# A change to a kernel

A Trainium2 kernel in Tile for eight cores. Each change is traced through the code before it is run; then its result is given, and at the end why.

## The inputs

From the reference program:

~~~python
kernel_name = 'mk_xattn_ffn_d1_seqx_r8_828e6c'
~~~

The reference program's inputs, by name, type and shape, before any split over the cores:

~~~text
x: bfloat16 [64, 128, 128]
ctx_768: bfloat16 [64, 77, 96]
L0_xattn_q_w: bfloat16 [128, 128]
L0_xattn_q_b: bfloat16 [128]
L0_xattn_kv_w: bfloat16 [96, 256]
L0_xattn_kv_b: bfloat16 [256]
L0_xattn_proj_w: bfloat16 [128, 128]
L0_xattn_proj_b: bfloat16 [128]
L0_ffn_gamma: bfloat16 [128]
L0_ffn_beta: bfloat16 [128]
L0_ffn_router_w: bfloat16 [8, 128]
L0_ffn_W1: bfloat16 [8, 128, 512]
L0_ffn_W2: bfloat16 [8, 512, 128]
~~~

## The kernel

This version passes the check below.

~~~python
import numpy as np
import ml_dtypes
from concourse import mybir, bass
from concourse.libnrt import PhysicalAddress, logical_to_physical_core_id
from concourse.kernels.custom_comms.operand import get_peer_info
SH = ("core_a", "core_b", "hbm")
def input_shard_spec():
    return {"x": (SH, None, None), "ctx_768": (SH, None, None)}
def route_to_rank0(arm, rank):
    base = arm.logical - arm.logical % 8
    src, dst = (PhysicalAddress.from_phys(logical_to_physical_core_id(base + r, arm.node_id_4, trn_type="TRN2"),
                                          node_id=arm.node_id_4) for r in (rank, 0))
    return get_peer_info(src, dst)
def kernel(tc, ins, outs):
    nc = tc.nc
    bf = mybir.dt.bfloat16
    f32 = mybir.dt.float32
    AF = mybir.ActivationFunctionType
    OP = mybir.AluOpType
    AX = mybir.AxisListType
    x, ctx = ins["x"], ins["ctx_768"]
    out = outs[0]
    B, N, D, M, C, H, E, F = 8, 128, 128, 77, 96, 16, 8, 512
    scale = 8.0 ** -0.5
    mk_d = nc.inline_tensor(np.eye(128).astype(ml_dtypes.bfloat16))
    mf_d = nc.inline_tensor(np.eye(128, dtype=np.float32))
    from contextlib import ExitStack
    with ExitStack() as st:
        cp = st.enter_context(tc.sbuf_pool(name="cp", bufs=1))
        wk = st.enter_context(tc.sbuf_pool(name="wk", bufs=2))
        ps = st.enter_context(tc.psum_pool(name="ps", bufs=1))
        ET = mybir.EngineType
        st.enter_context(tc.manual_schedule(engines={ET.PE, ET.Activation, ET.DVE, ET.Pool, ET.SP}))
        def pA(name):
            return ps.tile([128, 2, 512], f32, name=name, tag="A", bufs=3)
        def pS(name, tag, dt=f32):
            return ps.tile([128, 512 if dt == f32 else 1024], dt, name=name, tag=tag, bufs=1)
        xs = cp.tile([128, B, D], bf, name="xs")
        cs = cp.tile([M, B, C], bf, name="cs")
        qw = cp.tile([D, D], bf, name="qw")
        kvw = cp.tile([C + 1, 2 * D], bf, name="kvw")
        cols = cp.tile([128, 3], bf, name="cols")
        idb = cp.tile([128, 128], bf, name="idb")[:]
        idf = cp.tile([128, 128], f32, name="idf")[:]
        qbr = cp.tile([1, D], bf, name="qbr")
        pb = cp.tile([128, D], bf, name="pb")
        pw = cp.tile([D, D], bf, name="pw")
        rw = cp.tile([E, D], bf, name="rw")
        w1 = cp.tile([D, E, F], bf, name="w1")
        w2 = cp.tile([128, E, 4, D], bf, name="w2")
        xr = x[:, :, :].rearrange("b n d -> n b d")
        cr = ctx[:, :, :].rearrange("b m c -> m b c")
        w1r = ins["L0_ffn_W1"][:, :, :].rearrange("e d f -> d e f")
        w2r = ins["L0_ffn_W2"][:, :, :].rearrange("e (c f) d -> f e c d", f=128)
        nc.sync.dma_start(out=xs[:, 0:1], in_=xr[:, 0:1])
        nc.scalar.dma_start(out=cs[:, 0:2], in_=cr[:, 0:2])
        nc.sync.dma_start(out=idb, in_=mk_d[:, :])
        nc.scalar.dma_start(out=kvw[0:C], in_=ins["L0_xattn_kv_w"][:, :])
        nc.sync.dma_start(out=qw[:], in_=ins["L0_xattn_q_w"][:, :])
        nc.gpsimd.dma_start(out=kvw[C:C + 1], in_=ins["L0_xattn_kv_b"][:].unsqueeze(0))
        nc.sync.dma_start(out=xs[:, 1:2], in_=xr[:, 1:2])
        nc.sync.dma_start(out=cs[:, 2:8], in_=cr[:, 2:8])
        nc.sync.dma_start(out=xs[:, 2:4], in_=xr[:, 2:4])
        nc.gpsimd.dma_start(out=qbr[:], in_=ins["L0_xattn_q_b"][:].unsqueeze(0))
        nc.sync.dma_start(out=xs[:, 4:8], in_=xr[:, 4:8])
        nc.sync.dma_start(out=idf, in_=mf_d[:, :])
        nc.sync.dma_start(out=pw[:], in_=ins["L0_xattn_proj_w"][:, :])
        nc.sync.dma_start(out=pb[:], in_=ins["L0_xattn_proj_b"][:].unsqueeze(0).to_broadcast([128, D]))
        nc.sync.dma_start(out=cols[:, 1:2], in_=ins["L0_ffn_gamma"][:].unsqueeze(1))
        nc.sync.dma_start(out=cols[:, 2:3], in_=ins["L0_ffn_beta"][:].unsqueeze(1))
        nc.sync.dma_start(out=rw[:], in_=ins["L0_ffn_router_w"][:, :])
        for e0 in range(0, E, 4):
            nc.sync.dma_start(out=w1[:, e0:e0 + 4], in_=w1r[:, e0:e0 + 4])
            for e in range(e0, e0 + 4):
                nc.sync.dma_start(out=w2[:, e], in_=w2r[:, e])
        every = nc.dram_tensor("every", [8, B, N, D], bf)
        zt = cp.tile([128, 1, 1024], bf, name="zt")
        nc.gpsimd.memset(zt[:], 0.0)
        nc.sync.dma_start(out=every[:, :, :, :].flatten().rearrange("(p c f) -> p c f", p=128, f=1024),
                          in_=zt[:].to_broadcast([128, 8, 1024]))
        nh = cp.tile([128, 8], f32, name="nh")
        nc.gpsimd.memset(nh[:], -0.5)
        dummy = cp.tile([128, 1], f32, name="dummy")
        nc.scalar.activation(dummy[:], nh[:, 0:1], AF.Exp)
        mx = cp.tile([128, 3, 2, 4, 2, 16], bf, name="mx")
        qwp = cp.tile([D, 2, 4, 2, 16], bf, name="qwp")
        qbp = cp.tile([1, 2, 4, 2, 16], bf, name="qbp")
        one = cp.tile([1, 1], bf, name="one")
        ctxT = cp.tile([C + 1, B * M], bf, name="ctxT")
        v9 = cp.tile([M, B, H, 9], bf, name="v9")
        qbs = cp.tile([128, 2], f32, name="qbs")
        colf = cp.tile([128, 2], f32, name="colf")
        gam, bet = colf[:, 0:1], colf[:, 1:2]
        rwT = cp.tile([D, E], bf, name="rwT")
        xb = cp.tile([128, B, D], f32, name="xb")
        st1 = cp.tile([128, B, 6], f32, name="st1")
        mv1 = cp.tile([128, B, 2], f32, name="mv1")
        r1 = cp.tile([128, B], f32, name="r1")
        xn = cp.tile([128, B, D], bf, name="xn")
        xnT = cp.tile([D, B * N], bf, name="xnT")
        qT = cp.tile([128, 2, B * N], bf, name="qT")
        kb = cp.tile([128, B, 4, M], bf, name="kb")
        kwm = cp.tile([C + 1, 4, D], bf, name="kwm")
        nc.vector.memset(kwm[:], 0.0)
        for j in range(2):
            nc.vector.memset(kwm[C:C + 1].rearrange("c (s j) (g k) -> c s j g k", j=2, k=32)[:, :, j, :, 16 * j + 8], 1.0)
        nc.vector.memset(ctxT[C:C + 1, :], 1.0)
        nc.vector.memset(qwp[:], 0.0)
        nc.vector.memset(qbp[:], 0.0)
        nc.vector.memset(one[:], 1.0)
        nc.vector.memset(v9[:, :, :, 8:9], 1.0)
        nc.vector.memset(mx[:], 0.0)
        def q_pad(dst, src, eng):
            for k in range(2):
                eng.tensor_copy(dst[:, k, :, :, 0:8], src[:].rearrange("d (g s j k) -> d s g j k", g=4, s=2, j=2)[:, k])
        def kwm_build():
            for j in range(4):
                src = kvw[:, 0:D].rearrange("c (g k) -> c g k", g=4)[:, :, 8 * j:8 * j + 8]
                dst = kwm[:, j].rearrange("c (g k) -> c g k", g=4)[:, :, 16 * (j % 2):16 * (j % 2) + 8]
                nc.scalar.copy(dst, src)
        def ln_stats(b0, b1):
            for b in range(b0, b1):
                nc.vector.bn_stats(st1[:, b], xs[:, b])
            for b in range(b0, b1):
                nc.vector.bn_aggr(mv1[:, b], st1[:, b])
            nc.vector.tensor_scalar(r1[:, b0:b1], mv1[:, b0:b1, 1], 1e-5, None, op0=OP.add)
            nc.gpsimd.tensor_tensor(r1[:, b0:b1], r1[:, b0:b1], nh[:, 0:b1 - b0], op=OP.pow)
        def ln_apply(b0, b1, eng):
            for b in range(b0, b1):
                eng.tensor_scalar(xn[:, b], xs[:, b], mv1[:, b, 0:1], r1[:, b:b + 1], op0=OP.subtract, op1=OP.mult)
        def q_t(b0, b1, tag):
            tp = pS("tp", tag, bf)
            for b in range(b0, b1):
                nc.tensor.transpose(tp[:, (b - b0) * 128:(b - b0 + 1) * 128], xn[:, b], idb)
            nc.scalar.copy(xnT[:, b0 * 128:b1 * 128], tp[:, 0:(b1 - b0) * 128])
        def q_bias(tag):
            qbt = pS("qbt", tag)
            for k in range(2):
                nc.tensor.matmul(qbt[:, k:k + 1], lhsT=qbp[:, k].rearrange("o g j k -> o (g j k)"), rhs=one[:], start=True, stop=True)
            nc.vector.tensor_scalar(qbs[:], qbt[:, 0:2], scale, None, op0=OP.mult)
        def q_mm(b0, b1, tag):
            w = (b1 - b0) * 128
            if tag == "A":
                o = [pA("qp")[:, 0, 0:w], pS("qp", "M")[:, 0:w]]
            else:
                t = pS("qp", tag)
                o = [t[:, k * w:(k + 1) * w] for k in range(2)]
            for k in range(2):
                nc.tensor.matmul(o[k], lhsT=qwp[:, k].rearrange("d g j k -> d (g j k)"), rhs=xnT[:, b0 * 128:b1 * 128], start=True, stop=True)
            for k in range(2):
                dst = qT[:, k, b0 * 128:b1 * 128]
                if tag == "A" and k == 1:
                    nc.vector.tensor_scalar(dst, o[k], scale, qbs[:, k:k + 1], op0=OP.mult, op1=OP.add)
                else:
                    nc.scalar.activation(dst, o[k], AF.Identity, bias=qbs[:, k:k + 1], scale=scale)
        def c_t(b0, b1, tag, copy):
            ctp = pS("ctp", tag, bf)
            for b in range(b0, b1):
                nc.tensor.transpose(ctp[0:C, (b - b0) * 78:(b - b0) * 78 + M], cs[:, b], idb[0:M, 0:M])
            copy(ctxT[0:C, b0 * M:b1 * M].rearrange("c (b m) -> c b m", m=M),
                 ctp[0:C, 0:78 * (b1 - b0)].rearrange("c (b m) -> c b m", m=78)[:, :, 0:M])
        def k_mm(b0, b1, copy, js):
            w = (b1 - b0) * M
            for j0 in js:
                kp = pA("kp")
                for j in range(2):
                    nc.tensor.matmul(kp[:, j, 0:w], lhsT=kwm[:, j0 + j], rhs=ctxT[:, b0 * M:b1 * M], start=True, stop=True)
                copy(kb[:, b0:b1, j0:j0 + 2].rearrange("p b j m -> p j b m"), kp[:, :, 0:w].rearrange("p j (b m) -> p j b m", m=M))
        def k_mm1(b0, b1, j, tag, copy):
            w = (b1 - b0) * M
            kp = pS("kp1", tag)
            nc.tensor.matmul(kp[:, 0:w], lhsT=kwm[:, j], rhs=ctxT[:, b0 * M:b1 * M], start=True, stop=True)
            copy(kb[:, b0:b1, j], kp[:, 0:w].rearrange("p (b m) -> p b m", m=M))
        def v_mm(b0, b1, tag, with_rw=False):
            vp = pS("vp", tag)
            if with_rw:
                nc.tensor.matmul(vp[:, 384:384 + E], lhsT=rw[:], rhs=idb[0:E, 0:E], start=True, stop=True)
            for b in range(b0, b1):
                nc.tensor.matmul(vp[0:M, (b - b0) * 128:(b - b0 + 1) * 128], lhsT=ctxT[:, b * M:(b + 1) * M],
                                 rhs=kvw[:, D:2 * D], start=True, stop=True)
            nc.scalar.copy(v9[:, b0:b1, :, 0:8], vp[0:M, 0:(b1 - b0) * 128].rearrange("m (b h d) -> m b h d", h=H, d=8))
            if with_rw:
                nc.scalar.copy(rwT[:], vp[:, 384:384 + E])
        x1 = cp.tile([128, B, D], f32, name="x1")
        st2 = cp.tile([128, B, 6], f32, name="st2")
        mv2 = cp.tile([128, B, 2], f32, name="mv2")
        va = cp.tile([128, 4, 2, 2], f32, name="va")
        ra = cp.tile([128, 4, 2, 2], f32, name="ra")
        zs = cp.tile([128, B, D], f32, name="zs")
        mr = cp.tile([128, 4, 2], f32, name="mr")
        res = cp.tile([128, B, D], f32, name="res")
        nbf = cp.tile([D, B * N], bf, name="nbf")
        lg = cp.tile([128, B, E], f32, name="lg")
        S_of, nm_of, P_of, O_of, on_of, ot_of, nf_of = {}, {}, {}, {}, {}, {}, {}
        def s_mm(b, u):
            S = pA("S")
            S_of[b, u] = S
            for k in range(2):
                for gg in range(2):
                    g = 2 * u + gg
                    nc.tensor.matmul(S[:, gg, k * 2 * M:(k + 1) * 2 * M], lhsT=qT[32 * g:32 * g + 32, k, b * 128:(b + 1) * 128],
                                     rhs=kb[32 * g:32 * g + 32, b, 2 * k:2 * k + 2].rearrange("p j m -> p (j m)"), start=True, stop=True)
        def s_max(b, u):
            S = S_of[b, u]
            nc.vector.tensor_reduce(mx[:, b % 3, :, 2 * u:2 * u + 2, :, 8].rearrange("p s g j -> p g s j"), S[:, :, 0:4 * M].rearrange("p g (s j m) -> p g s j m", s=2, m=M),
                                    op=OP.max, axis=AX.X, negate=True)
        def nm_t(b):
            S = S_of[b, 1]
            for k in range(2):
                nc.tensor.matmul(S[:, k, 320:448], lhsT=mx[:, b % 3, k].rearrange("p g j k -> p (g j k)"), rhs=idb,
                                 start=True, stop=True)
        def nm_add(b):
            qa = wk.tile([128, 2, 128], bf, name="qa")
            nc.vector.tensor_tensor(qa[:], S_of[b, 1][:, :, 320:448], qT[:, :, b * 128:(b + 1) * 128], op=OP.add)
            nm_of[b] = qa
        def t_mm(b, u):
            T = pA("T")
            qa = nm_of[b]
            for j in range(4):
                for gg in range(2):
                    g = 2 * u + gg
                    nc.tensor.matmul(T[0:M, gg, j * 128:(j + 1) * 128], lhsT=kb[32 * g:32 * g + 32, b, j],
                                     rhs=qa[32 * g:32 * g + 32, j // 2], start=True, stop=True)
            P = wk.tile([M, 2, 512], bf, name="P", bufs=3)
            nc.scalar.activation(P[:], T[0:M], AF.Exp)
            P_of[b, u] = P
        def pv(b, u):
            if b % 2 == 0 and u == 0:
                O_of[b // 2] = pS("O", "O")
            O, P = O_of[b // 2], P_of[b, u]
            for gg in range(2):
                for j in range(4):
                    h = (2 * u + gg) * 4 + j
                    c0 = (b % 2) * 144 + h * 9
                    nc.tensor.matmul(O[:, c0:c0 + 9], lhsT=P[:, gg, j * 128:(j + 1) * 128], rhs=v9[:, b, h],
                                     start=True, stop=True)
        def norm(p):
            Ov = O_of[p][:, 0:288].rearrange("p (h d) -> p h d", d=9)
            rec = wk.tile([128, 2 * H, 1], f32, name="rec")
            nc.vector.reciprocal(rec[:], Ov[:, :, 8:9])
            on = wk.tile([128, 2 * H, 8], bf, name="on")
            nc.vector.tensor_tensor(on[:], Ov[:, :, 0:8], rec[:].to_broadcast([128, 2 * H, 8]), op=OP.mult)
            on_of[p] = on
        def o_t(p, z_of=None, tag="M", defer=False):
            tl = pS("otp", tag)
            if z_of is not None:
                z_mm(z_of, tl, 256)
            on = on_of[p][:].rearrange("p h d -> p (h d)")
            for i in range(2):
                nc.tensor.matmul(tl[:, i * 128:(i + 1) * 128], lhsT=on[:, i * 128:(i + 1) * 128], rhs=idb, start=True, stop=True)
            if z_of is not None:
                z_out(z_of, tl, 256)
            ot = wk.tile([128, 256], bf, name="ot")
            ot_of[p] = ot
            copy = lambda: (nc.scalar.copy if p < 2 else nc.vector.tensor_copy)(ot[:], tl[:, 0:256])
            if defer:
                return copy
            copy()
        def proj(p, z_of=None):
            pr = slice(2 * p, 2 * p + 2)
            pp = pS("pp", "M")
            if z_of is not None:
                z_mm(z_of, pp, 256)
            for i in range(2):
                nc.tensor.matmul(pp[:, i * 128:(i + 1) * 128], lhsT=ot_of[p][:, i * 128:(i + 1) * 128], rhs=pw[:], start=True, stop=True)
            nc.vector.tensor_tensor(x1[:, pr], pp[:, 0:256].rearrange("p (b d) -> p b d", d=D), xb[:, pr], op=OP.add)
            return pp
        def stat2(p):
            for b in (2 * p, 2 * p + 1):
                nc.vector.bn_stats(st2[:, b], x1[:, b])
        def stat2b(p):
            pr = slice(2 * p, 2 * p + 2)
            return [lambda b=b: nc.vector.bn_aggr(mv2[:, b], st2[:, b]) for b in (2 * p, 2 * p + 1)] + [
                lambda: nc.vector.tensor_scalar(va[:, p, :, 0], mv2[:, pr, 1], 1e-5, None, op0=OP.add),
                lambda: nc.vector.tensor_scalar(va[:, p, :, 1], mv2[:, pr, 1], 1.0 + 1e-5, 1e-10, op0=OP.mult, op1=OP.add)]
        def rstd2(p, aggr=True):
            pr = slice(2 * p, 2 * p + 2)
            if aggr:
                for f in stat2b(p):
                    f()
            nc.gpsimd.tensor_tensor(ra[:, p].rearrange("p b k -> p (b k)"), va[:, p].rearrange("p b k -> p (b k)"), nh[:, 0:4], op=OP.pow)
            if p < 1:
                zscale(p, nc.gpsimd)
        def resid(p):
            pr = slice(2 * p, 2 * p + 2)
            nc.gpsimd.tensor_tensor(mr[:, p], mv2[:, pr, 0], ra[:, p, :, 0], op=OP.mult)
            nc.gpsimd.tensor_scalar(ra[:, p, :, 0], ra[:, p, :, 0], 1.0, None, op0=OP.add)
            for i in range(2):
                b = 2 * p + i
                nc.gpsimd.tensor_scalar(res[:, b], x1[:, b], ra[:, p, i, 0:1], mr[:, p, i:i + 1], op0=OP.mult, op1=OP.subtract)
        def zscale(p, eng=nc.vector):
            for i in range(2):
                b = 2 * p + i
                eng.tensor_scalar(zs[:, b], x1[:, b], mv2[:, b, 0:1], ra[:, p, i, 1:2], op0=OP.subtract, op1=OP.mult)
        def z_mm(p, tl, c0):
            for i in range(2):
                nc.tensor.transpose(tl[:, c0 + i * 128:c0 + (i + 1) * 128], zs[:, 2 * p + i], idf)
        def z_out(p, tl, c0):
            nf = wk.tile([128, 256], f32, name="nf")
            if p < 1:
                nc.scalar.activation(nf[:], tl[:, c0:c0 + 256], AF.Identity, bias=bet, scale=gam)
                nc.gpsimd.tensor_copy(nbf[:, 0:256], nf[:])
            else:
                nc.vector.tensor_scalar(nf[:], tl[:, c0:c0 + 256], gam, bet, op0=OP.mult, op1=OP.add)
            hi = nbf[:, p * 256:(p + 1) * 256]
            if p > 0:
                nc.vector.tensor_copy(hi, nf[:])
            lo = wk.tile([128, 256], bf, name="lo")
            (nc.vector if p == 3 else nc.gpsimd).tensor_tensor(lo[:], nf[:], hi, op=OP.subtract)
            lo_of[p] = lo
        lo_of = {}
        m8 = cp.tile([128, B, 8], f32, name="m8")
        def logit(p0, p1, z_of=None, tag="M"):
            tl = pS("lp", tag)
            if z_of is not None:
                z_mm(z_of, tl, 256)
            n = 2 * (p1 - p0)
            for i in range(n):
                o = tl[:, i * E:(i + 1) * E]
                b = 2 * p0 + i
                nc.tensor.matmul(o, lhsT=nbf[:, b * 128:(b + 1) * 128], rhs=rwT[:], start=True, stop=False)
                nc.tensor.matmul(o, lhsT=lo_of[b // 2][:, (i % 2) * 128:(i % 2 + 1) * 128], rhs=rwT[:], start=False, stop=True)
            nc.vector.tensor_copy(lg[:, 2 * p0:2 * p1], tl[:, 0:n * E].rearrange("p (b e) -> p b e", e=E))
            for b in range(2 * p0, 2 * p1):
                nc.vector.max(m8[:, b], lg[:, b])
            if z_of is not None:
                z_out(z_of, tl, 256)
        le = cp.tile([128, B, E], f32, name="le")
        lt = cp.tile([128, 4, E], f32, name="lt")
        sm = cp.tile([128, B, 1], f32, name="sm")
        sel = cp.tile([128, B, E], f32, name="sel")
        wd = cp.tile([128, B, E], f32, name="wd")
        def router_e(g):
            q = slice(4 * g, 4 * g + 4)
            nc.vector.tensor_tensor(le[:, q], lg[:, q], m8[:, q, 0:1].to_broadcast([128, 4, E]), op=OP.subtract)
            nc.scalar.activation(le[:, q], le[:, q], AF.Tanh, scale=0.5 / 1.5)
        def router_w(g):
            q = slice(4 * g, 4 * g + 4)
            bc = lambda t: t.to_broadcast([128, 4, E])
            return [
                lambda: nc.vector.tensor_scalar(lt[:], le[:, q], -1.0, 1.0, op0=OP.mult, op1=OP.add),
                lambda: nc.vector.tensor_tensor(sel[:, q], lg[:, q], bc(m8[:, q, 1:2]), op=OP.is_ge),
                lambda: nc.vector.reciprocal(lt[:], lt[:]),
                lambda: nc.vector.scalar_tensor_tensor(le[:, q], le[:, q], 1.0, lt[:], op0=OP.add, op1=OP.mult),
                lambda: nc.vector.tensor_reduce(sm[:, q], le[:, q], op=OP.add, axis=AX.X),
                lambda: nc.vector.tensor_tensor(sel[:, q], sel[:, q], le[:, q], op=OP.mult),
                lambda: nc.vector.reciprocal(sm[:, q], sm[:, q]),
                lambda: nc.vector.tensor_tensor(wd[:, q], sel[:, q], bc(sm[:, q]), op=OP.mult),
            ]
        def weave(steps, others, every_n=2):
            others = list(others)
            for i, step in enumerate(steps):
                step()
                if others and i % every_n == every_n - 1:
                    others.pop(0)()
            for o in others:
                o()
        yb = cp.tile([128, B, D], bf, name="yb")
        hs_of = {}
        groups = [(0, 4), (4, 7), (7, 8)]
        def mm1(g, e, c2s=(0, 1)):
            b0, b1 = groups[g]
            w = (b1 - b0) * 128
            if 0 in c2s:
                hs_of[g, e] = wk.tile([128, 4, 512], bf, name="hs", bufs=6)
            hs = hs_of[g, e]
            rhs = nbf[:, b0 * 128:b1 * 128]
            if w == 128:
                hp = pA("hp")
                for c in range(4):
                    nc.tensor.matmul(hp[:, 0, c * 128:(c + 1) * 128], lhsT=w1[:, e, c * 128:(c + 1) * 128], rhs=rhs, start=True, stop=True)
                nc.scalar.activation(hs[:, :, 0:128], hp[:, 0].rearrange("p (c n) -> p c n", c=4), AF.Silu)
                return
            for c2 in c2s:
                hp = pA("hp")
                for c in range(2):
                    nc.tensor.matmul(hp[:, c, 0:w], lhsT=w1[:, e, (2 * c2 + c) * 128:(2 * c2 + c + 1) * 128], rhs=rhs, start=True, stop=True)
                nc.scalar.activation(hs[:, 2 * c2:2 * c2 + 2, 0:w], hp[:, :, 0:w], AF.Silu)
        hps = []
        def mm1_first(p, cs=(0, 1, 2, 3)):
            if p == 0:
                hps.append(pA("hp"))
                if len(cs) == 4:
                    hps.append(pA("hp"))
            for c in cs:
                nc.tensor.matmul(hps[c // 2][:, c % 2, p * 256:(p + 1) * 256], lhsT=w1[:, 0, c * 128:(c + 1) * 128],
                                 rhs=nbf[:, p * 256:(p + 1) * 256], start=True, stop=True)
            if p == 1:
                hs_of[0, 0] = wk.tile([128, 4, 512], bf, name="hs", bufs=6)
                for c2 in range(2):
                    nc.scalar.activation(hs_of[0, 0][:, 2 * c2:2 * c2 + 2], hps[c2][:], AF.Silu)
        def mm2(g, e, tag=None, defer=False):
            b0, b1 = groups[g]
            hs = hs_of[g, e]
            yp = pA("yp")[:, 0] if tag == "A" else pS("yp", tag or "MO"[e % 2])
            adds = []
            for t in range(b1 - b0):
                for c in range(4):
                    nc.tensor.matmul(yp[:, t * 128:(t + 1) * 128], lhsT=hs[:, c, t * 128:(t + 1) * 128], rhs=w2[:, e, c],
                                     start=(c == 0), stop=(c == 3))
            for t in range(b1 - b0):
                b = b0 + t
                y, w = yp[:, t * 128:(t + 1) * 128], wd[:, b, e:e + 1]
                def add(b=b, y=y, w=w):
                    nc.vector.scalar_tensor_tensor(res[:, b] if e < E - 1 else yb[:, b], y, w, res[:, b], op0=OP.mult, op1=OP.add)
                adds.append(add)
            if defer:
                return adds
            for add in adds:
                add()
        ov = out[:, :, :].rearrange("(r b) n d -> r b (n d)", r=8)
        def finish(k, b0, b1):
            dst = every[:, b0:b1]
            for arm in tc.SwitchCoreId([ET.Pool, ET.SP], n=256):
                rank = arm.logical % 8
                if rank == 0:
                    for b in range(b0, b1):
                        nc.sync.dma_start(out=out[b], in_=yb[:, b])
                    if k == 0:
                        cc.wait_entry_barrier(synchronizes=[every[:, :, :, :]])
                    inc = sum(route_to_rank0(arm, r).peer_dma_mask.bit_count() for r in range(1, 8)) * (b1 - b0)
                    cc.wait_inc(cc.sems[k], inc, acquire=[dst])
                    for b in range(b0, b1):
                        nc.sync.dma_start(out=ov[1:8, b], in_=every[1:8, b].rearrange("r n d -> r (n d)"))
                    continue
                peer = route_to_rank0(arm, rank)
                for b in range(b0, b1):
                    cc.remote_dma(every[rank, b], yb[:, b], remote_sem=cc.sems[k], pid=peer.peer_pid,
                                  routing_id=peer.peer_routing_id, dma_engine_mask=peer.peer_dma_mask)
        V, S, G = nc.vector.tensor_copy, nc.scalar.copy, nc.gpsimd
        ln_stats(0, 1)
        kwm_build()
        c_t(0, 2, "O", V)
        ln_apply(0, 1, nc.vector)
        q_pad(qwp, qw, nc.vector)
        q_pad(qbp, qbr, G)
        ln_stats(1, 2)
        k_mm(0, 2, V, (0,))
        q_t(0, 1, "M")
        k_mm(0, 2, S, (2,))
        q_bias("O")
        q_mm(0, 1, "A")
        c_t(2, 8, "O", S)
        ln_apply(1, 2, nc.vector)
        ln_stats(2, 4)
        ln_apply(2, 4, G)
        s_mm(0, 0)
        s_mm(0, 1)
        q_t(1, 2, "M")
        s_max(0, 0)
        s_max(0, 1)
        q_mm(1, 2, "M")
        v_mm(0, 2, "O")
        k_mm(2, 8, S, (0,))
        nm_t(0)
        nm_add(0)
        k_mm1(2, 8, 2, "O", S)
        s_mm(1, 0)
        q_t(2, 4, "M")
        s_max(1, 0)
        G.tensor_copy(colf[:], cols[:, 1:3])
        for b in range(6):
            odd = b % 2 == 1
            t_mm(b, 0)
            s_mm(b + 1, 1)
            if b == 0:
                q_mm(2, 4, "M")
            if b > 0:
                pv(b - 1, 1)
            s_max(b + 1, 1)
            if b == 0:
                k_mm1(2, 8, 3, "O", V)
            if b == 1:
                v_mm(5, 8, "M", True)
                ln_stats(6, 8)
                ln_apply(6, 8, G)
                G.tensor_tensor(xb[:], xs[:], pb[:].unsqueeze(1).to_broadcast([128, B, D]), op=OP.add)
            if b == 2:
                q_mm(4, 6, "M")
            if b == 4:
                q_mm(6, 8, "M")
            if not odd and b >= 2:
                norm(b // 2 - 1)
            if odd and b >= 3:
                proj((b - 3) // 2)
                stat2((b - 3) // 2)
            t_mm(b, 1)
            nm_t(b + 1)
            nm_add(b + 1)
            if b == 0:
                ln_stats(4, 6)
                ln_apply(4, 6, G)
            if b == 4:
                rstd2(0)
            s_mm(b + 2, 0)
            pv(b, 0)
            if b == 5:
                rstd2(1)
            s_max(b + 2, 0)
            if b == 0:
                v_mm(2, 5, "M")
            if b == 1:
                q_t(4, 6, "M")
            if b == 2 or b == 4:
                o_t(b // 2 - 1)
            if b == 3:
                q_t(6, 8, "M")
            if b == 5:
                tl = pS("ztp", "M")
                z_mm(0, tl, 0)
                z_out(0, tl, 0)
        t_mm(6, 0)
        s_mm(7, 1)
        pv(5, 1)
        s_max(7, 1)
        zscale(1)
        t_mm(6, 1)
        resid(0)
        nm_t(7)
        nm_add(7)
        mm1_first(0, (0, 1))
        norm(2)
        t_mm(7, 0)
        tl = pS("ztp", "M")
        z_mm(1, tl, 0)
        t_mm(7, 1)
        z_out(1, tl, 0)
        resid(1)
        pv(6, 0)
        pv(6, 1)
        mm1_first(0, (2, 3))
        mm1_first(1)
        pv(7, 0)
        o_t(2)
        pv(7, 1)
        norm(3)
        logit(0, 2)
        router_e(0)
        mm1(0, 1, (0,))
        proj(2)
        stat2(2)
        mm1(0, 1, (1,))
        cc = st.enter_context(tc.collective(replica_groups=[list(range(8))], shared_outs=[every[:, :, :, :]], sems=3))
        oc = o_t(3, tag="O", defer=True)
        weave(router_w(0), stat2b(2) + [oc], 1)
        rstd2(2, False)
        resid(2)
        mm2(0, 0, "M")
        mm1(0, 2)
        zscale(2)
        mm2(0, 1, "O")
        mm1(0, 3)
        pp = proj(3, 2)
        z_out(2, pp, 256)
        stat2(3)
        rstd2(3)
        resid(3)
        mm1(0, 4)
        mm2(0, 2, "O")
        mm1(0, 5)
        mm2(0, 3, "M")
        zscale(3)
        mm1(0, 6)
        mm2(0, 4, "O")
        mm2(0, 5, "M")
        logit(2, 3, z_of=3, tag="O")
        mm1(0, 7)
        ya = mm2(0, 6, "M", True)
        mm1(1, 0, (0,))
        ya[0]()
        ya[1]()
        logit(3, 4, tag="O")
        router_e(1)
        ya[2]()
        ya[3]()
        mm1(1, 0, (1,))
        mm1(1, 1, (0,))
        weave(router_w(1), mm2(0, 7, "O", True))
        finish(0, 0, 4)
        for e in range(1, E):
            mm1(1, e, (1,) if e == 1 else (0, 1))
            mm2(1, e - 1)
            if e in (3, 6):
                mm1(2, e // 3 - 1)
        mm1(2, 2)
        mm2(1, 7)
        finish(1, 4, 7)
        for e in range(3, E):
            mm1(2, e)
            mm2(2, e - 3, "A" if e == 4 else None)
        for e in range(5, E):
            mm2(2, e, "A" if e > 5 else None)
        finish(2, 7, 8)
~~~

## The check

Each version is built for the chip and then run in the instruction-level simulator with its race detector on. The run must end, and the outputs must be finite and agree with the reference within bounds. A version can fail by a data race, a semaphore race, a deadlock, NaN or inf, wrong values, a read of memory that it has not written, or a refusal by the build. The simulator fills memory that was never written with NaN and refuses most reads of bytes that still belong to an earlier tile. Tile gives a tile its slot at its first write; tiles of one tag take their slots in the order in which the code first writes them, while other ready work may be reordered; a deadlock over slots is found when the kernel is built.

## Change 1, to the kernel above

~~~diff
--- before.py
+++ after.py
@@ -31,8 +31,10 @@
         ps = st.enter_context(tc.psum_pool(name="ps", bufs=1))
         ET = mybir.EngineType
         st.enter_context(tc.manual_schedule(engines={ET.PE, ET.Activation, ET.DVE, ET.Pool, ET.SP}))
+        a_slot = [0]
         def pA(name):
-            return ps.tile([128, 2, 512], f32, name=name, tag="A", bufs=3)
+            a_slot[0] = (a_slot[0] + 1) % 3
+            return ps.tile([128, 2, 512], f32, name=name, tag="A%d" % a_slot[0], bufs=1)
         def pS(name, tag, dt=f32):
             return ps.tile([128, 512 if dt == f32 else 1024], dt, name=name, tag=tag, bufs=1)
         xs = cp.tile([128, B, D], bf, name="xs")
@@ -521,17 +523,17 @@
         mm1_first(0, (0, 1))
         norm(2)
         t_mm(7, 0)
+        t_mm(7, 1)
         tl = pS("ztp", "M")
         z_mm(1, tl, 0)
-        t_mm(7, 1)
         z_out(1, tl, 0)
         resid(1)
         pv(6, 0)
         pv(6, 1)
         mm1_first(0, (2, 3))
+        o_t(2)
         mm1_first(1)
         pv(7, 0)
-        o_t(2)
         pv(7, 1)
         norm(3)
         logit(0, 2)
~~~

### Trace

1. The diff, hunk by hunk.
   - Hunk 1: `pA` stops using tag "A" with `bufs=3`. It takes tags "A1", "A2", "A0" in turn by call count, each `bufs=1`, shape [128, 2, 512] f32.
   - Hunk 2a: `t_mm(7, 1)` moves above the second `ztp` tile (tag "M") and its `z_mm(1, tl, 0)`.
   - Hunk 2b: `o_t(2)` (tag "M") moves from after `pv(7, 0)` to between `mm1_first(0, (2, 3))` and `mm1_first(1)`.

2. PSUM space. One A tile is 2 × 512 × 4 = 4096 bytes, which is two banks. Three tags of one slot make six banks. "M" and "O" are 2 KiB each in either dtype, one bank apiece. The total is 8 of 8 banks, as before, so space closes.

3. What the new tags mean. Formerly a tile could take whichever of three slots was free. Now call n must take the slot of call n−3 and wait for every accessor of that tile. The question is whether any A tile outlives three later calls. Counting calls in the opening: kp #1, kp #2, qp #3 (`q_mm(0, 1, "A")`), S(0,0) #4, S(0,1) #5, kp #6 from `k_mm(2, 8, S, (0,))`, S(1,0) #7. `k_mm1` and the other `q_mm` calls use `pS`.
   - #4 needs #1, read by the first kb copy.
   - #5 needs #2, read by the ScalarE copy.
   - #6 needs #3, read by the two qT writes.
   - #7 needs #4, read by `s_max(0, 0)`.
   All those readers are issued earlier and depend on earlier matmuls.

4. Loop trip b=0: T(0,0) #8, S(1,1) #9, T(0,1) #10, S(2,0) #11.
   - #8 needs #5, S(0,1), whose last reader is `nm_add(0)`, already issued.
   - #9 needs #6, read by its kb copy.
   - #10 needs #7, read by `s_max(1, 0)`.
   - #11 needs #8, read by the Exp of `t_mm(0, 0)`.
   Trip b=3 has #20 to #23. T(3,0) #20 needs S(3,1) #17, freed by `nm_add(3)` in trip 2. S(4,1) #21 needs T(2,1) #18. T(3,1) #22 needs S(4,0) #19, freed by `s_max(4, 0)`. S(5,0) #23 needs #20. Trip b=5 has #28 to #31 with the same pattern. The loop closes.

5. After the loop: T(6,0) #32, S(7,1) #33, T(6,1) #34. #32 needs S(6,1) #29, freed by `nm_add(6)`. #33 needs T(5,1) #30, read by Exp. #34 needs S(7,0) #31, freed by `s_max(7, 0)`. Then `mm1_first(0, (0, 1))` runs `hps.append(pA("hp"))`. `if len(cs) == 4` is false, so exactly one tile is made: hps[0] is #35. 35 mod 3 = 2, tag "A2". It needs T(6,0) #32, read by Exp, so it gets its slot.

6. Next T(7,0) is #36 and the moved T(7,1) is #37. #36 needs S(7,1) #33, freed by `nm_add(7)`. #37 needs #34, read by Exp. The second `ztp`, both `pv(6, ...)` calls and the resid work call no `pA`. `mm1_first(0, (2, 3))` makes hps[1], #38, and 38 mod 3 = 2: tag "A2" again, the slot of hps[0].

7. Is hps[0] free by then? Its second half is written in `mm1_first(1)` by `hps[c // 2][:, c % 2, p * 256:(p + 1) * 256]` for c=0,1, and its last reader is `nc.scalar.activation(hs_of[0, 0][:, 2 * c2:2 * c2 + 2], hps[c2][:], AF.Silu)`, also there. Those matmuls come after hps[1]'s first matmul in PE program order. `manual_schedule` names `ET.PE`, so the queue keeps that order, and the Trainium skill says TensorE pulls only LDWEIGHTS ahead while MATMULs stay in program order. Hence hps[1]'s first write waits for the Silu of hps[0], the Silu waits for the p=1 matmuls, and these stand behind hps[1]'s write. That is a cycle. Under the old tag, T(7,0)'s slot, freed by its Exp, could serve hps[1].

8. Does hunk 2b matter? `o_t(2)` reads `on_of[2]`, written by the earlier `norm(2)`. Its "M" tile follows `ztp`, whose reader `z_out(1, tl, 0)` is already issued, and its own copy to `ot` frees it before `logit(0, 2)`. `proj(2)` still comes later. It closes.

9. Does hunk 2a matter? T(7,1) needs `nm_of[7]`, already issued. P has `bufs=3`: P(7,1) replaces P(6,0), read by `pv(6, 0)`, which comes later on PE. But the matmuls of `t_mm(7, 1)` write PSUM; only its Exp waits for that slot. ScalarE then waits, while `z_mm(1)` and `pv(6, 0)` need nothing after that Exp: `z_out(1)` is VectorE work. P(6,0) to P(7,1) spans exactly three tiles, so no second cycle forms.

10. Weighing: the cycle on tag "A2" between hps[0] (#35) and hps[1] (#38) follows from the fixed PE order alone, with no dependence on timing. Everything else closes. The forecast is a slot deadlock, found when the kernel is built.

Verdict before the run: it deadlocks (chance of passing: 3 in 100).

### Result

The version deadlocked.

~~~text
concourse.bass_interp.DeadlockException: Deadlock detected!
Tile hp_831 (needed by I-832, InstMatmult from kernel.py::388) is waiting for a slot of tag 'A2' of pool 'ps' (bufs=1); all of that tag's slots are held by hp_773.
If the tiles on a line above must be live at the same time, raise bufs= for their tag or give some of them another tag.
Core 0, ins I-833, InstMatmult from kernel.py::388 deadlocked waiting for instruction I-832, InstMatmult from kernel.py::388 to start in instruction I-833
Core 0, ins I-835, InstMatmult from kernel.py::252 deadlocked waiting for instruction I-833, InstMatmult from kernel.py::388 to start in instruction I-835
Core 0, ins I-836, InstMatmult from kernel.py::252 deadlocked waiting for instruction I-835, InstMatmult from kernel.py::252 to start in instruction I-836
Core 0, ins I-838, InstTensorCopy from kernel.py::257 deadlocked waiting for instruction I-836, InstMatmult from kernel.py::252 to complete in instruction I-838
Core 0, ins I-838, InstTensorCopy from kernel.py::257 deadlocked waiting for instruction I-835, InstMatmult from kernel.py::252 to complete in instruction I-838
Core 0, ins I-839, InstMatmult from kernel.py::388 deadlocked waiting for instruction I-836, InstMatmult from kernel.py::252 to start in instruction I-839
Core 0, ins I-840, InstMatmult from kernel.py::388 deadlocked waiting for instruction I-839, InstMatmult from kernel.py::388 to start in instruction I-840
Core 0, ins I-841, InstMatmult from kernel.py::388 deadlocked waiting for instruction I-832, InstMatmult from concourse/kernel
~~~

## Trying a fix

Step 7 of the trace already found this fault: hp_831 is hps[1], hp_773 is hps[0], and I-832 is the first matmul of `mm1_first(0, (2, 3))`, waiting for tag 'A2'. I-839 and I-840 are matmuls of `mm1_first(1)` behind it. The message is cut after that.

~~~diff
--- before.py
+++ after.py
@@ -382,4 +382,6 @@
         def mm1_first(p, cs=(0, 1, 2, 3)):
             if p == 0:
+                if hps:
+                    a_slot[0] += 1
                 hps.append(pA("hp"))
                 if len(cs) == 4:
~~~

After T(7,1) the counter is 1, so the extra step sends hps[1] to "A0", freed by the Exp of T(7,0). The next tiles take "A1", freed by the Exp of T(7,1) after `pv(6, 0)`, and "A2", freed by the Silu of hps[0]. Space stays eight banks. The shifted phase afterwards meets only tiles that are read promptly. The remaining risk is a fault behind the moved `o_t(2)`, whose operands and slot come from earlier work. Chance of passing: 93 in 100.

The patched version passed the check.

The run confirms that one skipped step of the rotation ends the deadlock, and the check passes; the patched version was not run on a chip. The patch cures the fault for the check and keeps both moves of hunk 2, which no run tested apart. It gives up strict rotation: "A2" is passed over once, and hps[1] waits for the reader of T(7,0)'s slot.

## Why change 1 failed

The rule comes from the code and the message: two tiles that must be live at the same time cannot share a one-slot tag. Before the change the shared tag "A" with `bufs=3` protected the same `mm1_first` lines, because hps[1] could take the slot that the Exp of T(7,0) frees, whatever its place in the count.

On a chip. The build stops while the instructions are being ordered, so no program exists and nothing reaches a chip.

The trace in hindsight. The forecast was right, and by the real cause. Step 7 decided it, resting on steps 5 and 6.

Of two side remarks in step 9, the first is false and the second is incomplete. "P(6,0) to P(7,1) spans exactly three tiles" should be four: P(6,0), P(6,1), P(7,0), P(7,1); the first three fill `bufs=3`. "`z_out(1)` is VectorE work" is incomplete: for p=1 the `lo` subtract runs on `nc.gpsimd`. P(7,1) still waits only for P(6,0), and no part of `z_out(1)` runs on ScalarE, so that step's conclusion stands.

Step 3 also errs where it says that #3 is read by "the two qT writes". In `q_mm(0, 1, "A")` only the k=0 write on ScalarE reads the `pA` tile, while the k=1 write reads a `pS` tile of tag "M". That one reader is issued before #6, so the step's conclusion holds.

The patched version keeps both moves of hunk 2, so its pass bears out the conclusions of steps 8 and 9 for this check: the moves together bring no second fault.

To carry over. When a tag with several slots is split into one-slot tags used in rotation, number the calls and check, for each call that reuses a tag, that no remaining write or read of the old tile stands behind the new tile's first write on a queue kept in order (as by `manual_schedule`), or needs that write itself or something behind it. A remaining read on another engine that needs neither that write nor anything behind it only makes it wait.
